# A change to a kernel

A Trainium2 kernel in Tile. Each change is traced through the code before it is run; then its result is given, and at the end why.

## The inputs

From the reference program:

~~~python
kernel_name = 'mk_pixart_seq_d1_seqx_r2_67aa4b'
~~~

The reference program's inputs, by name, type and shape:

~~~text
x: float32 [16, 1024, 512]
ctx_1024: float32 [16, 64, 512]
cond_1024: float32 [16, 512]
L0_xcond_Wq: float32 [512, 512]
L0_xcond_bq: float32 [512]
L0_xcond_Wkv: float32 [512, 1024]
L0_xcond_bkv: float32 [1024]
L0_xcond_Wp: float32 [512, 512]
L0_xcond_bp: float32 [512]
L0_xcond_Wss_q: float32 [512, 1024]
L0_xcond_bss_q: float32 [1024]
L0_xcond_Wss_kv: float32 [512, 1024]
L0_xcond_bss_kv: float32 [1024]
~~~

## The kernel

This version passes the check below.

~~~python
import math
from contextlib import ExitStack
import concourse.bass as bass
import concourse.tile as tile
from concourse import mybir
from concourse._compat import with_exitstack
from concourse.masks import make_identity
F32 = mybir.dt.float32
AF = mybir.ActivationFunctionType
ALU = mybir.AluOpType
AX = mybir.AxisListType
PSUM = bass.MemoryType.PSUM
P = 128
EPS = 1e-5
@with_exitstack
def cross_attention_block(
    ctx: ExitStack,
    tc: tile.TileContext,
    x: bass.AP,
    context: bass.AP,
    cond: bass.AP,
    w_q: bass.AP,
    b_q: bass.AP,
    w_kv: bass.AP,
    b_kv: bass.AP,
    w_p: bass.AP,
    b_p: bass.AP,
    w_ss_q: bass.AP,
    b_ss_q: bass.AP,
    w_ss_kv: bass.AP,
    b_ss_kv: bass.AP,
    out: bass.AP,
):
    nc = tc.nc
    B, LQ, H = x.shape
    LKV = context.shape[1]
    NH = 16
    DH = H // NH
    NC = H // P
    HPC = P // DH
    TB = 512
    NT = TB // P
    BPB = LQ // TB
    NB = B * BPB
    NJ = TB // 32
    HK = LKV // 2
    SCALE = 1.0 / math.sqrt(DH)
    assert H == 512 and 2 * LKV == P and BPB == 2 and NC == 4 and HPC == 4 and B == 16
    const = ctx.enter_context(tc.tile_pool(name="const", bufs=1))
    xpool = ctx.enter_context(tc.tile_pool(name="xpool", bufs=2))
    hpool = ctx.enter_context(tc.tile_pool(name="hpool", bufs=1))
    qpool = ctx.enter_context(tc.tile_pool(name="qpool", bufs=2))
    big = ctx.enter_context(tc.tile_pool(name="big", bufs=1))
    rpool = ctx.enter_context(tc.tile_pool(name="rpool", bufs=1))
    opool = ctx.enter_context(tc.tile_pool(name="opool", bufs=1))
    kvpool = ctx.enter_context(tc.tile_pool(name="kvpool", bufs=1))
    dram = ctx.enter_context(tc.tile_pool(name="dram", bufs=2, space=bass.MemoryType.DRAM))
    small = ctx.enter_context(tc.tile_pool(name="small", bufs=3))
    ps_s = ctx.enter_context(tc.tile_pool(name="ps_s", bufs=2, space=PSUM))
    ps_m = ctx.enter_context(tc.tile_pool(name="ps_m", bufs=1, space=PSUM))
    ctx.enter_context(tc.manual_schedule())
    nc.scalar.preload_act_table_set("natural_log_exp_and_others")
    ring = [0, 1, 2, 3]
    def bank(name, k=None):
        if k is None:
            k = ring.pop(0)
            ring.append(k)
        return ps_m.tile([P, TB], F32, tag=f"mm{k}", name=name)
    early = opool.tile([P, NC, TB], F32, tag="ot", name="early").rearrange("p c n -> p (c n)")
    room = [0]
    def early_tile(p, n):
        room[0] += n
        return early[:p, room[0] - n : room[0]]
    c_sb = early_tile(B, H)
    nc.sync.dma_start(c_sb, cond)
    ctx_tiles, x_tiles, r_tiles = {}, {}, {}
    def load_context(b):
        t = kvpool.tile([P, H], F32, tag="ctx", name=f"ctx_{b}")
        nc.sync.dma_start(t, context[b : b + 2].rearrange("b k h -> (b k) h"))
        ctx_tiles[b] = t
    def rows_of(a, i):
        b, s = divmod(i, BPB)
        return a[b, s * TB : (s + 1) * TB, :].rearrange("(t p) h -> p t h", p=P)
    def load_x(i):
        t = xpool.tile([P, NT, H], F32, tag="x", name=f"x_{i}")
        nc.sync.dma_start(t, rows_of(x, i))
        x_tiles[i] = t
    def load_residual(i):
        tag = "r" if i < NB - 1 else "x"
        r = xpool.tile([P, NT, H], F32, tag=tag, name=f"r_{i}")
        nc.sync.dma_start(r, rows_of(x, i))
        r_tiles[i] = r
    w_ss = {}
    def load_scale_shift(name, w):
        for j in range(2):
            t = big.tile([P, NC, H], F32, tag=f"big{len(w_ss)}", name=f"wss_{name}_{j}")
            nc.sync.dma_start(t, w[:, j * H : (j + 1) * H].rearrange("(c p) o -> p c o", p=P))
            w_ss[name, j] = t
    load_x(0)
    NBR = 6 * NC
    brow = early_tile(NBR, P)
    at = 0
    for src, n in ((b_ss_q, 2 * NC), (b_ss_kv, 2 * NC), (b_q, NC), (b_kv[0:H], NC)):
        nc.sync.dma_start(brow[at : at + n, :], src.rearrange("(r f) -> r f", f=P))
        at += n
    load_scale_shift("q", w_ss_q)
    w_q_sb = const.tile([P, NC, H], F32, name="w_q_sb")
    nc.sync.dma_start(w_q_sb, w_q.rearrange("(c p) o -> p c o", p=P))
    load_context(0)
    load_x(1)
    load_scale_shift("kv", w_ss_kv)
    w_kv_sb = const.tile([P, NC, 2 * H], F32, name="w_kv_sb")
    nc.sync.dma_start(w_kv_sb, w_kv.rearrange("(c p) o -> p c o", p=P))
    b_v_sb = const.tile([P, P], F32, name="b_v_sb")
    for c in range(NC):
        nc.sync.dma_start(
            b_v_sb[c * 32 : (c + 1) * 32, :],
            b_kv[H + c * P : H + (c + 1) * P].rearrange("(o h) -> o h", o=1).to_broadcast([32, P]),
        )
    b_p_sb = const.tile([P, H], F32, name="b_p_sb")
    w_p_sb = const.tile([P, NC, H], F32, name="w_p_sb")
    def load_projection_bias():
        nc.sync.dma_start(b_p_sb, b_p.rearrange("(o h) -> o h", o=1).to_broadcast([P, H]))
    def load_projection():
        nc.sync.dma_start(w_p_sb, w_p.rearrange("(c p) o -> p c o", p=P))
    ident = const.tile([P, P], F32, name="ident")
    make_identity(nc, ident)
    eps_sb = const.tile([P, 1], F32, name="eps_sb")
    nc.vector.memset(eps_sb, EPS)
    ln_half = const.tile([P, 1], F32, name="ln_half")
    nc.vector.memset(ln_half, -math.log(2.0))
    BW = 32
    silu_t = early_tile(P, NC * BW).rearrange("p (c b) -> p c b", c=NC)
    nc.vector.memset(silu_t, 0.0)
    pc = bank("pc")
    for c in range(NC):
        nc.tensor.transpose(
            pc[:, c * B : (c + 1) * B], c_sb[:, c * P : (c + 1) * P], ident[:B, :B]
        )
    pcv = pc[:, : NC * B].rearrange("p (c b) -> p c b", c=NC)
    den = early_tile(P, NC * B).rearrange("p (c b) -> p c b", c=NC)
    nc.scalar.activation(den, pcv, AF.Exp, scale=-1.0)
    nc.vector.tensor_scalar_add(den, den, 1.0)
    nc.vector.reciprocal(den, den)
    nc.vector.tensor_tensor(silu_t[:, :, :B], pcv, den, ALU.mult)
    bias_t = const.tile([P, NBR], F32, name="bias_t")
    bq_t = bias_t[:, 4 * NC : 5 * NC]
    bk_t = bias_t[:, 5 * NC : 6 * NC]
    def biases():
        pb = bank("pb")
        nc.tensor.transpose(pb[:, :NBR], brow, ident[:NBR, :NBR])
        nc.vector.tensor_copy(bias_t, pb[:, :NBR])
    ss, ssr = {}, {}
    def scale_shift_rows(name, h):
        pss = bank(f"pss_{name}_{h}")
        for c in range(NC):
            for p in range(NC):
                nc.tensor.matmul(
                    pss[32 * p : 32 * p + 32, :P],
                    lhsT=silu_t[:, c, :],
                    rhs=w_ss[name, h][:, c, p * P : (p + 1) * P],
                    start=(c == 0),
                    stop=(c == NC - 1),
                )
        ssr[name, h] = early_tile(P, P)
        nc.vector.tensor_copy(ssr[name, h], pss[:, :P])
    def scale_shift(name, off, h):
        pst = bank(f"pst_{name}_{h}")
        nc.tensor.transpose(pst[:, :P], ssr.pop((name, h)), ident)
        if h == 0:
            ss[name] = const.tile([P, 2 * NC, BW], F32, name=f"ss_{name}")
        at = h * NC
        t = ss[name][:, at : at + NC, :]
        nc.vector.tensor_tensor(
            t,
            pst[:, :P].rearrange("f (p b) -> f p b", p=NC),
            bias_t[:, off + at : off + at + NC].unsqueeze(2).to_broadcast([P, NC, BW]),
            ALU.add,
        )
        if h == 0:
            nc.vector.tensor_scalar_add(t, t, 1.0)
    def row_stats(mv, r):
        bs = small.tile([P, 6], F32, tag="bs", name="bs")
        nc.vector.bn_stats(bs, r)
        nc.vector.bn_aggr(mv, bs)
    def rstd_of(mv, n, tag, apart):
        most = NT + 1 if tag == "q" else 1
        rstd = small.tile([P, 2, most], F32, tag=f"rstd{tag}", name=f"rstd{tag}")
        work = small.tile([P, 4, most], F32, tag=f"work{tag}", name=f"work{tag}")
        whole, rstd, work = rstd, rstd[:, :, :n], work[:, :, :n]
        half, w, ve, minus = (work[:, k, :] for k in range(4))
        mean, var = mv[:, :, 0], mv[:, :, 1]
        nc.scalar.activation(half, var, AF.Ln, bias=eps_sb)
        nc.scalar.activation(half, half, AF.Exp, scale=-0.5, bias=ln_half)
        if apart:
            nc.scalar.activation(w, half, AF.Square, scale=2.0)
            nc.scalar.activation(ve, var, AF.Identity, bias=eps_sb)
            nc.scalar.mul(minus, mean, -1.0)
            nc.gpsimd.tensor_tensor(w, ve, w, ALU.mult)
            nc.gpsimd.tensor_scalar(w, w, -1.0, 3.0, ALU.mult, ALU.add)
            nc.gpsimd.tensor_tensor(rstd[:, 0, :], w, half, ALU.mult)
            nc.gpsimd.tensor_tensor(rstd[:, 1, :], rstd[:, 0, :], minus, ALU.mult)
        else:
            tt = nc.vector.scalar_tensor_tensor
            tt(w, half, -4.0, half, ALU.mult, ALU.mult)
            tt(w, var, EPS, w, ALU.add, ALU.mult)
            tt(rstd[:, 0, :], w, 3.0, half, ALU.add, ALU.mult)
            tt(rstd[:, 1, :], rstd[:, 0, :], -1.0, mean, ALU.mult, ALU.mult)
        return whole
    q_mv, q_rstd, kv_rstd = {}, {}, {}
    def q_stats(i, ts=range(NT), kvb=None):
        if ts[0] == 0:
            q_mv[i] = small.tile([P, NT + 1, 2], F32, tag="mvq", name=f"mvq_{i}")
        for t in ts:
            row_stats(q_mv[i][:, t, :], x_tiles[i][:, t, :])
        if kvb is not None:
            row_stats(q_mv[i][:, NT, :], ctx_tiles[kvb])
    def q_scale(i, kvb=None):
        n = NT if kvb is None else NT + 1
        q_rstd[i] = rstd_of(q_mv.pop(i)[:, :n, :], n, "q", i > 1)
        if kvb is not None:
            kv_rstd[kvb] = (q_rstd[i], NT)
    kv_mv = {}
    def kv_stats(b):
        kv_mv[b] = small.tile([P, 1, 2], F32, tag="mvk", name=f"mvk_{b}")
        row_stats(kv_mv[b][:, 0, :], ctx_tiles[b])
    def kv_scale(b):
        kv_rstd[b] = (rstd_of(kv_mv.pop(b), 1, "k", b > 0), 0)
    def normalise(dst, src, rstd, j):
        nc.scalar.activation(
            dst, src, AF.Identity, bias=rstd[:, 1, j : j + 1], scale=rstd[:, 0, j : j + 1]
        )
    def hidden(i, ts):
        for t in ts:
            normalise(x_tiles[i][:, t, :], x_tiles[i][:, t, :], q_rstd[i], t)
    def residual(i, ts=range(NT)):
        for t in ts:
            nc.gpsimd.tensor_add(r_tiles[i][:, t, :], r_tiles[i][:, t, :], b_p_sb)
    k_tiles, v_tiles, xk_tiles, hk_tiles = {}, {}, {}, {}
    def context_hidden(b):
        hk = kvpool.tile([P, H], F32, tag="hk", name=f"hk_{b}")
        normalise(hk, ctx_tiles.pop(b), *kv_rstd.pop(b))
        hk_tiles[b] = hk
    def spare(name):
        return ps_s.tile([P, 2, TB], F32, tag="s", name=name)[:, 0, :]
    def context_turned(b, pt):
        hk = hk_tiles.pop(b)
        for c in range(NC):
            nc.tensor.transpose(pt[:, c * P : (c + 1) * P], hk[:, c * P : (c + 1) * P], ident)
        xk_tiles[b] = kvpool.tile([P, NC, P], F32, tag="xk", name=f"xk_{b}")
    pkt_tiles = {}
    def context_scaled(b):
        pkt_tiles[b] = spare(f"pkt_{b}")
        context_turned(b, pkt_tiles[b])
    def by_batch(t):
        return t.rearrange("p c (j k) -> p c j k", j=2)
    def of_batches(b, at):
        t = ss["kv"][:, at : at + NC, b : b + 2]
        return t.unsqueeze(3).to_broadcast([P, NC, 2, LKV])
    def context_scale(b):
        pt = pkt_tiles.pop(b).rearrange("p (c k) -> p c k", c=NC)
        nc.vector.tensor_tensor(by_batch(xk_tiles[b]), by_batch(pt), of_batches(b, 0), ALU.mult)
    def context_shift(b):
        xk = by_batch(xk_tiles[b])
        nc.gpsimd.tensor_tensor(xk, xk, of_batches(b, NC), ALU.add)
    def context_features(b):
        pt = bank(f"pkt_{b}")
        context_turned(b, pt)
        xk = xk_tiles[b]
        sk = ss["kv"]
        for c in range(NC):
            for j in range(2):
                at = c * P + j * LKV
                nc.scalar.activation(
                    xk[:, c, j * LKV : (j + 1) * LKV],
                    pt[:, at : at + LKV],
                    AF.Identity,
                    scale=sk[:, c, b + j : b + j + 1],
                    bias=sk[:, NC + c, b + j : b + j + 1],
                )
    pk_tiles = {}
    def key_products(b, pk):
        xk = xk_tiles[b]
        pk_tiles[b] = pk
        for o in range(NC):
            for c in range(NC):
                nc.tensor.matmul(
                    pk[:, o * P : (o + 1) * P],
                    lhsT=w_kv_sb[:, c, o * P : (o + 1) * P],
                    rhs=xk[:, c, :],
                    start=(c == 0),
                    stop=(c == NC - 1),
                )
    def key_tiles(b):
        pk = pk_tiles.pop(b)
        kt = kvpool.tile([P, NC, P], F32, tag="kt", name=f"kt_{b}", bufs=2)
        nc.vector.tensor_tensor(
            kt,
            pk.rearrange("p (c k) -> p c k", c=NC),
            bk_t.unsqueeze(2).to_broadcast([P, NC, P]),
            ALU.add,
        )
        for j in range(2):
            k_tiles[b + j] = kt[:, :, j * LKV : (j + 1) * LKV]
    pv_tiles = {}
    def keys(b):
        key_products(b, bank(f"pk_{b}"))
        key_tiles(b)
    def value_products(b, pv=None):
        xk = xk_tiles.pop(b)
        pv = bank(f"pv_{b}") if pv is None else pv
        pv = pv.rearrange("p (j z f) -> p j z f", j=2, z=2)
        for j in range(2):
            for z in range(2):
                at = j * LKV + z * HK
                for k in range(NC):
                    for c in range(NC):
                        nc.tensor.matmul(
                            pv[c * 32 : (c + 1) * 32, j, z, :],
                            lhsT=xk[:, k, at : at + HK],
                            rhs=w_kv_sb[:, k, H + c * P : H + (c + 1) * P],
                            start=(k == 0),
                            stop=(k == NC - 1),
                        )
        pv_tiles[b] = pv
    def value_tiles(b):
        pv = pv_tiles.pop(b)
        for j in range(2):
            vt = kvpool.tile([P, 2, P], F32, tag="vt", name=f"vt_{b + j}", bufs=4)
            nc.vector.tensor_tensor(
                vt, pv[:, j], b_v_sb.unsqueeze(1).to_broadcast([P, 2, P]), ALU.add
            )
            v_tiles[b + j] = vt
    xt_tiles, qt_tiles, wq_tiles, ht_tiles = {}, {}, {}, {}
    bqs = const.tile([P, NC, BW], F32, name="bqs")
    bqs_rows = early_tile(P, P)
    def query_bias_rows():
        pbq = bank("pbq")
        for c in range(NC):
            for o in range(NC):
                nc.tensor.matmul(
                    pbq[32 * o : 32 * o + 32, :P],
                    lhsT=ss["q"][:, NC + c, :],
                    rhs=w_q_sb[:, c, o * P : (o + 1) * P],
                    start=(c == 0),
                    stop=(c == NC - 1),
                )
        nc.vector.tensor_copy(bqs_rows, pbq[:, :P])
    def query_bias():
        pbt = bank("pbt")
        nc.tensor.transpose(pbt[:, :P], bqs_rows, ident)
        nc.vector.tensor_tensor(
            bqs,
            pbt[:, :P].rearrange("p (o b) -> p o b", o=NC),
            bq_t.unsqueeze(2).to_broadcast([P, NC, BW]),
            ALU.add,
        )
    def query_weights(b):
        t = qpool.tile([P, NC, H], F32, tag="wq", name=f"wq_{b}")
        for c in range(NC):
            scale = ss["q"][:, c, b : b + 1]
            if b == 0 and c % 2:
                nc.vector.tensor_scalar_mul(t[:, c, :], w_q_sb[:, c, :], scale)
            else:
                nc.scalar.mul(t[:, c, :], w_q_sb[:, c, :], scale)
        wq_tiles[b] = t
    def turn(i, ts):
        if ts[0] == 0:
            ht_tiles[i] = hpool.tile([P, 4, NC, NT, 32], F32, tag="ht", name=f"ht_{i}")
        for t in ts:
            nc.vector.transpose(
                ht_tiles[i][:, :, :, t, :].rearrange("p k c b -> p c k b"),
                x_tiles[i][:, t, :].rearrange("p (c k b) -> p c k b", c=NC, k=4),
            )
        if ts[-1] == NT - 1:
            x_tiles.pop(i)
    def move(i):
        ht = ht_tiles.pop(i)
        xt = qpool.tile([P, 4, NC, NT * 32], F32, tag="xt", name=f"xt_{i}")
        for k in range(4):
            for g in range(4):
                (nc.scalar if i == 1 and k > 1 else nc.sync).dma_start(
                    xt[32 * k : 32 * k + 32, g],
                    ht[32 * g : 32 * g + 32, k].rearrange("p c t b -> p c (t b)"),
                )
        xt_tiles[i] = xt
    def first_features(ts):
        if 0 in ts:
            xt_tiles[0] = qpool.tile([P, 4, NC, P], F32, tag="xt", name="xt_0")
        for t in ts:
            pt = bank(f"pxt_{t}")
            for c in range(NC):
                nc.tensor.transpose(
                    pt[:, c * P : (c + 1) * P], x_tiles[0][:, t, c * P : (c + 1) * P], ident
                )
            dst = xt_tiles[0][:, t].rearrange("p c n -> p (c n)")
            if t % 2:
                nc.vector.tensor_copy(dst, pt)
            else:
                nc.scalar.copy(dst, pt)
        if ts[-1] == NT - 1:
            x_tiles.pop(0)
    pq_tiles = {}
    def queries(i, o, later=False):
        xt, b = xt_tiles[i], i // BPB
        w = wq_tiles.get(b, w_q_sb)
        if o == 0:
            tag = "vb" if i in (1, 3) else "qt"
            qt_tiles[i] = qpool.tile([P, NC, TB], F32, tag=tag, name=f"qt_{i}", bufs=1)
        pq = bank(f"pq_{i}_{o}")
        for c in range(NC):
            nc.tensor.matmul(
                pq.rearrange("p (g n) -> p g n", g=4),
                lhsT=w[:, c, o * P : (o + 1) * P],
                rhs=xt[:, :, c, :],
                start=(c == 0),
                stop=(c == NC - 1),
            )
        pq_tiles[i, o] = pq
        if not later:
            queried(i, o)
    def queried(i, o):
        pq, b = pq_tiles.pop((i, o)), i // BPB
        dst = qt_tiles[i][:, o, :]
        if i > 0:
            dst = dst.rearrange("p (t g b) -> p g t b", t=NT, g=4)
            pq = pq.rearrange("p (g t b) -> p g t b", g=4, t=NT)
        bias = bqs[:, o, b : b + 1] if b in wq_tiles else bq_t[:, o : o + 1]
        nc.scalar.activation(dst, pq, AF.Identity, bias=bias)
    def scale_features(i, cs=range(NC)):
        xt, b = xt_tiles[i], i // BPB
        for c in cs:
            nc.scalar.activation(
                xt[:, :, c, :],
                xt[:, :, c, :],
                AF.Identity,
                scale=ss["q"][:, c, b : b + 1],
                bias=ss["q"][:, NC + c, b : b + 1],
            )
    HO, HT, HC = H // 2, TB // 2, NC // 2
    sums_of = {}
    def query_half(m, k):
        return w_q_sb[:, k * HC : (k + 1) * HC, m * HO : (m + 1) * HO]
    def query_weight_sums():
        t = qpool.tile([P, 4, HC, HO], F32, tag="wq", name="wq_sums")
        sums_of["wq"] = t
        tt = nc.gpsimd.tensor_tensor
        tt(t[:, 0], query_half(1, 0), query_half(1, 1), ALU.add)
        tt(t[:, 1], t[:, 0], query_half(0, 0), ALU.subtract)
        tt(t[:, 2], query_half(0, 0), query_half(1, 0), ALU.subtract)
        tt(t[:, 3], query_half(0, 1), t[:, 1], ALU.subtract)
    def feature_half(i, k, n):
        return xt_tiles[i][:, 2 * n : 2 * n + 2, k * HC : (k + 1) * HC, :]
    def feature_sums(i):
        if "xt" not in sums_of:
            sums_of["xt"] = qpool.tile([P, 4, 2, HC, P], F32, tag="wq", name="xt_sums")
        t = sums_of["xt"]
        tt = nc.gpsimd.tensor_tensor
        b12 = feature_half(i, 0, 1)
        tt(t[:, 0], feature_half(i, 1, 1), b12, ALU.subtract)
        tt(b12, b12, feature_half(i, 0, 0), ALU.subtract)
        tt(t[:, 1], feature_half(i, 1, 1), b12, ALU.subtract)
        tt(t[:, 2], feature_half(i, 1, 0), t[:, 1], ALU.subtract)
    qa = {}
    def query_product(i, n):
        w, t = sums_of["wq"], sums_of["xt"]
        a, x = {
            1: (query_half(0, 0), feature_half(i, 0, 0)),
            2: (query_half(0, 1), feature_half(i, 1, 0)),
            3: (w[:, 3], feature_half(i, 1, 1)),
            4: (query_half(1, 1), t[:, 2]),
            5: (w[:, 0], feature_half(i, 0, 1)),
            6: (w[:, 1], t[:, 1]),
            7: (w[:, 2], t[:, 0]),
        }[n]
        k = 0 if n in (1, 6, 5, 3) else 1
        new = n in (1, 7)
        if new:
            qa[k] = bank(f"pq_{i}_{n}", k)
        for m in range(2):
            for c in range(HC):
                nc.tensor.matmul(
                    qa[k][:, m * HT : (m + 1) * HT].rearrange("p (g n) -> p g n", g=2),
                    lhsT=a[:, c, m * P : (m + 1) * P],
                    rhs=x[:, :, c, :],
                    start=new and m == 0 and c == 0,
                    stop=c == HC - 1,
                    skip_group_check=True,
                )
    def query_seed(i):
        qa[1] = bank(f"pq_{i}_2", 1)
        nc.scalar.copy(qa[1], qa[0])
    def query_places(i, n, k, m):
        pq = qa[k][:, m % 2 * HT : (m % 2 + 1) * HT]
        dst = qt_tiles[i][:, m, :].rearrange("p (t g b) -> p g t b", t=NT, g=4)
        return (
            pq.rearrange("p (g t b) -> p g t b", g=2, t=NT),
            dst[:, 2 * n : 2 * n + 2],
        )
    def query_out(i, n):
        k, m, h = {2: (1, 0, 0), 6: (0, 1, 0), 7: (1, 1, 1), 3: (0, 0, 1)}[n]
        if n == 2:
            qt_tiles[i] = qpool.tile([P, NC, TB], F32, tag="qt", name=f"qt_{i}", bufs=1)
        for o in (2 * m, 2 * m + 1):
            src, dst = query_places(i, h, k, o)
            nc.scalar.activation(dst, src, AF.Identity, bias=bq_t[:, o : o + 1])
    def query_added(i, n):
        k, h = {5: (0, 1), 4: (1, 0)}[n]
        for o in (2, 3):
            src, dst = query_places(i, h, k, o)
            nc.vector.tensor_tensor(dst, src, dst, ALU.add)
    s_tiles, m_tiles = {}, {}
    def scores(i, z, crossed=False):
        kt, qt = k_tiles[i // BPB], qt_tiles[i]
        pss = [ps_s.tile([P, 2, TB], F32, tag="s", name=f"ps_{i}_{z}_{e}") for e in range(2)]
        for r in range(HPC):
            rows = slice(32 * r, 32 * r + 32)
            for c in range(NC):
                nc.tensor.matmul(
                    pss[r // 2][32 * c : 32 * c + 32, r % 2, :],
                    lhsT=kt[rows, c, z * HK : (z + 1) * HK],
                    rhs=qt[rows, c, :],
                    start=True,
                    stop=True,
                )
        if z == 0:
            m_tiles[i] = small.tile([P, 2, HPC, NJ], F32, tag="m2", name=f"m2_{i}")
        s_sb = big.tile([P, HPC, TB], F32, tag=f"big{i % 2 * 2 + z}", name=f"s_{i}_{z}")
        def maximum(e):
            nc.vector.tensor_reduce(
                m_tiles[i][:, z, 2 * e : 2 * e + 2, :],
                pss[e].rearrange("p r (j a) -> p r j a", a=32),
                AX.X,
                ALU.max,
                apply_transpose=True,
            )
        def copied(e):
            nc.scalar.copy(s_sb[:, 2 * e : 2 * e + 2, :], pss[e])
        for step in (
            ((maximum, 0), (copied, 1), (maximum, 1), (copied, 0))
            if crossed
            else ((maximum, 0), (copied, 0), (maximum, 1), (copied, 1))
        ):
            step[0](step[1])
        s_tiles[i, z] = s_sb
    def both(dst, src, op):
        nc.vector.tensor_reduce(dst, src.rearrange("p z r j -> p (r j) z"), AX.X, op)
    def spread(i, src, name, other=False):
        if other:
            t = qpool.tile([P, 4, NC, NT * 32], F32, tag="xt", name=name)
            t = t.rearrange("p g c n -> p (g c n)")
        else:
            t = rpool.tile([P, HPC * TB], F32, tag="spread", name=name)
        nc.vector.transpose(t, src.unsqueeze(2).to_broadcast([P, HPC * NJ, 32]))
        return t.rearrange("p (r q) -> p r q", r=HPC)
    mb_tiles = {}
    def maxima(i):
        m = small.tile([P, HPC * NJ], F32, tag="m", name=f"m_{i}")
        both(m, m_tiles.pop(i), ALU.max)
        mb_tiles[i] = spread(i, m, f"mb_{i}", other=i == NB - 1)
    def subtract(i, eng=nc.gpsimd, zs=(0, 1)):
        for z in zs:
            eng.tensor_tensor(s_tiles[i, z], s_tiles[i, z], mb_tiles[i], ALU.subtract)
    l_tiles = {}
    def weights(i, z):
        p = s_tiles[i, z]
        nc.scalar.activation(p, p, AF.Exp, scale=SCALE)
    def sums(i, z):
        if z == 0:
            l_tiles[i] = small.tile([P, 2, HPC, NJ], F32, tag="l2", name=f"l2_{i}")
        nc.vector.tensor_reduce(
            l_tiles[i][:, z],
            s_tiles[i, z].rearrange("p r (j a) -> p r j a", a=32),
            AX.X,
            ALU.add,
            apply_transpose=True,
        )
    vb_tiles = {}
    def inverse(i):
        v = small.tile([P, HPC * NJ], F32, tag="v", name=f"v_{i}")
        both(v, l_tiles.pop(i), ALU.add)
        nc.vector.reciprocal(v, v)
        vb_tiles[i] = spread(i, v, f"vb_{i}", other=i in (1, NB - 1))
    def divide(i, eng=nc.gpsimd):
        vb = vb_tiles.pop(i)
        for z in range(2):
            eng.tensor_tensor(s_tiles[i, z], s_tiles[i, z], vb, ALU.mult)
    sum_tiles, lt_tiles, vt_rows = {}, {}, {}
    def total(i):
        t = big.tile([P, HPC, TB], F32, tag=f"big{(i + 1) % 2 * 2}", name=f"sum_{i}")
        nc.gpsimd.tensor_tensor(t, s_tiles[i, 0], s_tiles[i, 1], ALU.add)
        sum_tiles[i] = t
    def row_total(i):
        lt_tiles[i] = small.tile([P, HPC, NJ], F32, tag="lt", name=f"lt_{i}")
        nc.vector.tensor_reduce(
            lt_tiles[i],
            sum_tiles.pop(i).rearrange("p r (j a) -> p r j a", a=32),
            AX.X,
            ALU.add,
            apply_transpose=True,
        )
    def inverse_rows(i):
        lt = lt_tiles.pop(i)
        nc.vector.reciprocal(lt, lt)
        v = small.tile([P, NC, NJ], F32, tag="vr", name=f"vr_{i}")
        d = dram.tile([NC, 32, HPC, NJ], F32, tag="lt", name=f"ltd_{i}")
        nc.sync.dma_start(d.rearrange("c a r j -> (c a) r j"), lt)
        for r in range(HPC):
            nc.sync.dma_start(v[32 * r : 32 * r + 32], d[:, :, r, :].rearrange("c a j -> a c j"))
        vt_rows[i] = v
    def spread_rows(i):
        v = vt_rows.pop(i).rearrange("p c j -> p (c j)")
        t = qpool.tile([P, NC, TB], F32, tag="vb", name=f"vb_{i}", bufs=1)
        nc.vector.transpose(
            t.rearrange("p c q -> p (c q)"), v.unsqueeze(2).to_broadcast([P, NC * NJ, 32])
        )
        vb_tiles[i] = t
    def divided(i):
        vb = vb_tiles.pop(i)
        ot_tiles[i] = opool.tile([P, NC, TB], F32, tag="ot", name=f"ot_{i}")
        for e in range(2):
            cs = slice(2 * e, 2 * e + 2)
            nc.vector.tensor_tensor(ot_tiles[i][:, cs, :], po_tiles[i][e], vb[:, cs, :], ALU.mult)
    po_tiles, ot_tiles = {}, {}
    def mix(i, apart=True):
        vt = v_tiles[i // BPB]
        if apart:
            pairs = [ps_s.tile([P, 2, TB], F32, tag="s", name=f"po_{i}_{e}") for e in range(2)]
            po = [pairs[c // 2][:, c % 2, :] for c in range(NC)]
            po_tiles[i] = pairs
        else:
            po = [bank(f"po_{i}_{c}") for c in range(NC)]
            po_tiles[i] = po
        for z in range(2):
            p = s_tiles.pop((i, z))
            for c in range(NC):
                rows = slice(32 * c, 32 * c + 32)
                for r in range(HPC):
                    nc.tensor.matmul(
                        po[c][32 * r : 32 * r + 32, :],
                        lhsT=vt[rows, z, 32 * r : 32 * r + 32],
                        rhs=p[rows, r, :],
                        start=(z == 0),
                        stop=(z == 1),
                    )
    def mixed(i, es=(0, 1)):
        if es[0] == 0:
            if i == NB - 2:
                ot = hpool.tile([P, 4, NC, NT, 32], F32, tag="ht", name=f"ot_{i}")
                ot_tiles[i] = ot.rearrange("p k c t b -> p k (c t b)")
            else:
                ot_tiles[i] = opool.tile([P, NC, TB], F32, tag="ot", name=f"ot_{i}")
        n = NC // len(po_tiles[i])
        for e in es:
            for c in range(2 * e, 2 * e + 2, n):
                dst = ot_tiles[i][:, c : c + n, :] if n > 1 else ot_tiles[i][:, c, :]
                nc.scalar.copy(dst, po_tiles[i][c // n])
    pp_tiles = {}
    def project(i, t, later=False):
        pp = bank(f"pp_{i}_{t}")
        for c in range(NC):
            nc.tensor.matmul(
                pp,
                lhsT=ot_tiles[i][:, c, t * P : (t + 1) * P],
                rhs=w_p_sb[:, c, :],
                start=(c == 0),
                stop=(c == NC - 1),
            )
        pp_tiles[i, t] = pp
        if not later:
            projected(i, t)
    def projected(i, t):
        r = r_tiles[i]
        nc.vector.tensor_add(r[:, t, :], pp_tiles.pop((i, t)), r[:, t, :])
        nc.sync.dma_start(rows_of(out, i)[:, t, :], r[:, t, :])
        if t == NT - 1:
            r_tiles.pop(i)
    WT = const.tile([P, 4, HC, HO], F32, name="WT")
    def half_weights(k, o):
        return w_p_sb[:, k * HC : (k + 1) * HC, o * HO : (o + 1) * HO]
    def weight_sums():
        tt = nc.gpsimd.tensor_tensor
        tt(WT[:, 0], half_weights(0, 1), half_weights(1, 1), ALU.add)
        tt(WT[:, 1], WT[:, 0], half_weights(0, 0), ALU.subtract)
        tt(WT[:, 2], half_weights(0, 0), half_weights(0, 1), ALU.subtract)
        tt(WT[:, 3], half_weights(1, 0), WT[:, 1], ALU.subtract)
        tt(b_diff, b_second, b_first, ALU.subtract)
    b_first, b_second = b_p_sb[:, :HO], b_p_sb[:, HO:]
    b_diff = const.tile([P, HO], F32, name="b_diff")
    acc = {}
    def biased(i, k):
        acc[k] = bank(f"pp_{i}_{k}", k)
        b = b_first if k == 2 else b_diff
        b = b.unsqueeze(1).to_broadcast([P, 2, HO])
        nc.scalar.copy(acc[k].rearrange("p (t h) -> p t h", t=2), b)
    s1_tiles, s2_tiles = {}, {}
    def half_rows(i, m, k):
        return ot_tiles[i][:, k * HC : (k + 1) * HC, m * HT : (m + 1) * HT]
    def row_sums(i, n):
        tt = nc.gpsimd.tensor_tensor
        if n == 0:
            s1_tiles[i] = opool.tile([P, HC, HT], F32, tag="s1", name=f"s1_{i}")
            tt(s1_tiles[i], half_rows(i, 1, 0), half_rows(i, 0, 0), ALU.subtract)
            tt(half_rows(i, 1, 0), half_rows(i, 1, 1), half_rows(i, 1, 0), ALU.subtract)
        else:
            s2_tiles[i] = opool.tile([P, HC, HT], F32, tag="s2", name=f"s2_{i}")
            tt(s2_tiles[i], half_rows(i, 1, 1), s1_tiles[i], ALU.subtract)
            tt(half_rows(i, 0, 1), half_rows(i, 0, 1), s2_tiles[i], ALU.subtract)
    def product(i, n):
        rows, cols = {
            1: (lambda: half_rows(i, 0, 0), half_weights(0, 0)),
            2: (lambda: half_rows(i, 0, 1), half_weights(1, 0)),
            3: (lambda: half_rows(i, 1, 1), WT[:, 3]),
            4: (lambda: half_rows(i, 0, 1), half_weights(1, 1)),
            5: (lambda: s1_tiles.pop(i), WT[:, 0]),
            6: (lambda: s2_tiles.pop(i), WT[:, 1]),
            7: (lambda: half_rows(i, 1, 0), WT[:, 2]),
        }[n]
        rows = rows()
        k = 2 if n in (1, 6, 5, 3) else 3
        if n == 2:
            acc[k] = bank(f"pp_{i}_{n}", k)
        for t in range(2):
            for c in range(HC):
                nc.tensor.matmul(
                    acc[k][:, t * HO : (t + 1) * HO],
                    lhsT=rows[:, c, t * P : (t + 1) * P],
                    rhs=cols[:, c, :],
                    start=n == 2 and t == 0 and c == 0,
                    stop=c == HC - 1,
                    skip_group_check=True,
                )
    def added(i, n):
        m, o = {1: (0, 0), 2: (0, 0), 6: (0, 1), 7: (1, 1), 5: (1, 1), 4: (0, 1), 3: (1, 0)}[n]
        r = r_tiles[i][:, 2 * m : 2 * m + 2, o * HO : (o + 1) * HO]
        k = 2 if n in (1, 6, 5, 3) else 3
        nc.vector.tensor_add(r, acc[k].rearrange("p (t h) -> p t h", t=2), r)
        if n in (3, 4):
            nc.sync.dma_start(
                rows_of(out, i)[:, 2 * m : 2 * m + 2, :], r_tiles[i][:, 2 * m : 2 * m + 2, :]
            )
        if n == 3:
            r_tiles.pop(i)
    q_stats(0)
    q_scale(0)
    hidden(0, range(NT))
    biases()
    scale_shift_rows("q", 0)
    first_features((0, 1))
    scale_shift("q", 0, 0)
    scale_shift_rows("q", 1)
    first_features((2,))
    scale_shift("q", 0, 1)
    first_features((3,))
    query_weights(0)
    query_bias_rows()
    kv_stats(0)
    kv_scale(0)
    queries(0, 0, later=True)
    context_hidden(0)
    query_bias()
    queried(0, 0)
    q_stats(1)
    q_scale(1)
    hidden(1, (0, 1))
    queries(0, 1)
    hidden(1, (2, 3))
    load_x(2)
    load_residual(0)
    load_projection_bias()
    for h in range(2):
        scale_shift_rows("kv", h)
    turn(1, range(NT))
    move(1)
    load_projection()
    load_x(3)
    queries(0, 2)
    for h in range(2):
        scale_shift("kv", 2 * NC, h)
    context_features(0)
    q_stats(2)
    q_scale(2)
    queries(0, 3)
    keys(0)
    hidden(2, range(NT))
    scores(0, 0)
    turn(2, range(NT))
    move(2)
    load_context(2)
    load_x(4)
    load_residual(1)
    residual(0)
    value_products(0)
    scores(0, 1)
    maxima(0)
    subtract(0, nc.vector, (0,))
    value_tiles(0)
    subtract(0, nc.vector, (1,))
    queries(1, 0)
    query_weights(1)
    queries(1, 1)
    weights(0, 0)
    queries(1, 2)
    weights(0, 1)
    sums(0, 0)
    queries(1, 3)
    query_weight_sums()
    sums(0, 1)
    inverse(0)
    divide(0)
    scores(1, 0)
    queries(2, 0)
    q_stats(3)
    queries(2, 1)
    q_scale(3)
    scores(1, 1)
    maxima(1)
    subtract(1)
    queries(2, 2)
    hidden(3, (0, 1))
    mix(0, apart=False)
    mixed(0)
    hidden(3, (2, 3))
    queries(2, 3)
    turn(3, range(NT))
    move(3)
    kv_stats(2)
    q_stats(4)
    project(0, 0)
    weights(1, 0)
    sums(1, 0)
    project(0, 1)
    weights(1, 1)
    residual(1)
    load_x(5)
    q_scale(4)
    kv_scale(2)
    scores(2, 0)
    sums(1, 1)
    inverse(1)
    divide(1)
    project(0, 2)
    context_hidden(2)
    hidden(4, (0, 1))
    scores(2, 1)
    maxima(2)
    subtract(2)
    weight_sums()
    hidden(4, (2, 3))
    project(0, 3)
    queries(3, 0)
    queries(3, 1)
    queries(3, 2)
    turn(4, range(NT))
    load_residual(2)
    move(4)
    mix(1)
    mixed(1)
    q_stats(5)
    weights(2, 0)
    queries(3, 3)
    project(1, 0)
    sums(2, 0)
    weights(2, 1)
    project(1, 1)
    sums(2, 1)
    inverse(2)
    divide(2)
    q_scale(5)
    context_features(2)
    scale_features(4)
    project(1, 2)
    load_x(6)
    scores(3, 0, crossed=True)
    project(1, 3)
    ring[:] = [0, 1]
    scores(3, 1)
    maxima(3)
    subtract(3)
    queries(4, 0)
    load_residual(3)
    hidden(5, (0, 1))
    biased(2, 2)
    mix(2)
    mixed(2)
    hidden(5, (2, 3))
    q_stats(6)
    turn(5, range(NT))
    move(5)
    q_scale(6)
    row_sums(2, 0)
    load_x(7)
    queries(4, 1)
    product(2, 1)
    added(2, 1)
    product(2, 2)
    weights(3, 0)
    added(2, 2)
    biased(2, 3)
    weights(3, 1)
    total(3)
    queries(4, 2)
    keys(2)
    hidden(6, range(NT))
    scale_features(5)
    row_sums(2, 1)
    turn(6, range(NT))
    load_x(8)
    product(2, 7)
    q_stats(7)
    value_products(2)
    value_tiles(2)
    row_total(3)
    inverse_rows(3)
    queries(4, 3)
    feature_sums(5)
    move(6)
    q_scale(7)
    for i in range(4, NB - 2):
        a, b, n, f = i - 1, i - 2, i + 1, i + 2
        kvb = i // 4 * 2 + 2
        kv = i % 4 if kvb < B else None
        if kv == 0:
            load_context(kvb)
        scores(i, 0, crossed=True)
        product(b, 6)
        added(b, 6)
        query_product(n, 1)
        query_seed(n)
        added(b, 7)
        scores(i, 1)
        product(b, 5)
        added(b, 5)
        maxima(i)
        subtract(i)
        product(b, 4)
        if i + 3 < NB:
            hidden(i + 3, (0, 1, 2))
        query_product(n, 2)
        query_out(n, 2)
        product(b, 3)
        spread_rows(a)
        if i + 3 < NB:
            hidden(i + 3, (3,))
        added(b, 4)
        added(b, 3)
        biased(a, 2)
        load_residual(i)
        mix(a)
        divided(a)
        row_sums(a, 0)
        query_product(n, 6)
        weights(i, 0)
        query_out(n, 6)
        if kv == 1:
            context_hidden(kvb)
        scale_features(f, (0, 1))
        product(a, 1)
        if i + 4 < NB:
            q_stats(i + 4, (0,))
        added(a, 1)
        product(a, 2)
        if i + 4 < NB:
            q_stats(i + 4, (1,))
        added(a, 2)
        weights(i, 1)
        total(i)
        query_product(n, 7)
        query_out(n, 7)
        biased(a, 3)
        scale_features(f, (2, 3))
        row_sums(a, 1)
        if kv == 1:
            context_scaled(kvb)
        if kv == 2:
            key_products(kvb, spare(f"pk_{kvb}"))
        if kv == 3:
            value_products(kvb, spare(f"pv_{kvb}"))
        if i + 3 < NB:
            turn(i + 3, range(NT))
        if i + 5 < NB:
            load_x(i + 5)
        elif i == NB - 3:
            load_residual(NB - 1)
        query_product(n, 5)
        query_added(n, 5)
        if i + 4 < NB:
            q_stats(i + 4, (2,))
        if kv == 1:
            context_scale(kvb)
        if kv == 2:
            key_tiles(kvb)
        if kv == 3:
            value_tiles(kvb)
        query_product(n, 4)
        query_added(n, 4)
        if i + 4 < NB:
            q_stats(i + 4, (3,), kvb=kvb if kv == 0 else None)
        query_product(n, 3)
        query_out(n, 3)
        if f < NB - 1:
            feature_sums(f)
        else:
            residual(i)
        product(a, 7)
        row_total(i)
        inverse_rows(i)
        if i + 3 < NB:
            move(i + 3)
        if i + 4 < NB:
            q_scale(i + 4, kvb=kvb if kv == 0 else None)
        if kv == 1:
            context_shift(kvb)
    y, z = NB - 2, NB - 1
    residual(z)
    scores(y, 0, crossed=True)
    product(y - 2, 6)
    added(y - 2, 6)
    added(y - 2, 7)
    scores(y, 1)
    product(y - 2, 5)
    added(y - 2, 5)
    maxima(y)
    subtract(y, nc.vector)
    queries(z, 0)
    product(y - 2, 4)
    product(y - 2, 3)
    spread_rows(y - 1)
    added(y - 2, 4)
    added(y - 2, 3)
    ring[:] = [1, 2, 3, 0]
    load_residual(y)
    mix(y - 1)
    divided(y - 1)
    weights(y, 0)
    queries(z, 1)
    sums(y, 0)
    weights(y, 1)
    residual(y)
    queries(z, 2)
    sums(y, 1)
    queries(z, 3)
    inverse(y)
    divide(y)
    scores(z, 0)
    project(y - 1, 0)
    scores(z, 1)
    maxima(z)
    project(y - 1, 1)
    subtract(z, nc.vector)
    project(y - 1, 2, later=True)
    mix(y)
    weights(z, 0)
    mixed(y, (0,))
    weights(z, 1)
    mixed(y, (1,))
    sums(z, 0)
    projected(y - 1, 2)
    sums(z, 1)
    inverse(z)
    divide(z, nc.vector)
    project(y - 1, 3)
    project(y, 0)
    project(y, 1)
    project(y, 2)
    mix(z)
    mixed(z)
    project(y, 3)
    for t in range(NT):
        project(z, t)
_INS = [
    "x",
    "ctx_1024",
    "cond_1024",
    "L0_xcond_Wq",
    "L0_xcond_bq",
    "L0_xcond_Wkv",
    "L0_xcond_bkv",
    "L0_xcond_Wp",
    "L0_xcond_bp",
    "L0_xcond_Wss_q",
    "L0_xcond_bss_q",
    "L0_xcond_Wss_kv",
    "L0_xcond_bss_kv",
]
_OUTS = [((16, 1024, 512), "float32")]
def kernel(**inputs):
    import numpy as _np
    import concourse.bacc as _bacc
    import concourse.tile as _tile
    from concourse import mybir as _mybir
    from concourse.bass_utils import run_bass_kernel_spmd as _run
    nc = _bacc.Bacc("TRN2", target_bir_lowering=False, num_devices=1)
    arrays, args = {}, []
    for name in _INS:
        a = _np.ascontiguousarray(inputs[name])
        arrays[f"in_{name}_dram"] = a
        args.append(nc.dram_tensor(f"in_{name}_dram", a.shape, _mybir.dt.from_np(a.dtype), kind="ExternalInput").ap())
    for i, (shape, dtype) in enumerate(_OUTS):
        dt = _mybir.dt.from_np(_np.dtype(dtype))
        args.append(nc.dram_tensor(f"out_{i}_dram", shape, dt, kind="ExternalOutput").ap())
    with _tile.TileContext(nc) as tc:
        cross_attention_block(tc, *args)
    r = _run(nc, [arrays], core_ids=[0])
    return r.results[0]["out_0_dram"]
~~~

## The check

Each version is built for the chip and then run in the instruction-level simulator with its race detector on. The run must end, and the outputs must be finite and agree with the reference within bounds. A version can fail by a data race, a semaphore race, a deadlock, NaN or inf, wrong values, a read of memory that it has not written, or a refusal by the build. The simulator fills memory that was never written with NaN and refuses most reads of bytes that still belong to an earlier tile. Tile gives a tile its slot at its first write; tiles of one tag take their slots in the order in which the code first writes them, while other ready work may be reordered; a deadlock over slots is found when the kernel is built. The race detector takes semaphore waits and drains, with what follows from them, as order. Queue order serves between TensorE's matmuls and transposes, except in the row-tile case below; on another engine it does not order a compute instruction's write after an earlier compute instruction's read, whatever the distance. It also counts as data races, when nothing orders them, two engines on one PSUM bank and 32-partition quadrant, reads included; two matmuls from different row tiles of one tiling mode into one bank and quadrant; and two Pool instructions in which different Q7 cores both read or both write the same 16 partitions, the cores being counted from each operand's start partition. A wait on an engine's compute instruction covers its earlier compute instructions. Most reads of SBUF or PSUM bytes last written under another tensor's name are refused, padding included.

## Change 1, to the kernel above

~~~diff
--- before.py
+++ after.py
@@ -82,7 +82,7 @@
         b, s = divmod(i, BPB)
         return a[b, s * TB : (s + 1) * TB, :].rearrange("(t p) h -> p t h", p=P)
     def load_x(i):
-        t = xpool.tile([P, NT, H], F32, tag="x", name=f"x_{i}")
+        t = xpool.tile([P, NT, H], F32, tag="r" if i == 3 else "x", name=f"x_{i}")
         nc.sync.dma_start(t, rows_of(x, i))
         x_tiles[i] = t
     def load_residual(i):
@@ -112,11 +112,10 @@
     w_kv_sb = const.tile([P, NC, 2 * H], F32, name="w_kv_sb")
     nc.sync.dma_start(w_kv_sb, w_kv.rearrange("(c p) o -> p c o", p=P))
     b_v_sb = const.tile([P, P], F32, name="b_v_sb")
-    for c in range(NC):
-        nc.sync.dma_start(
-            b_v_sb[c * 32 : (c + 1) * 32, :],
-            b_kv[H + c * P : H + (c + 1) * P].rearrange("(o h) -> o h", o=1).to_broadcast([32, P]),
-        )
+    def load_value_bias():
+        for c in range(NC):
+            b = b_kv[H + c * P : H + (c + 1) * P].rearrange("(o h) -> o h", o=1)
+            nc.sync.dma_start(b_v_sb[c * 32 : (c + 1) * 32, :], b.to_broadcast([32, P]))
     b_p_sb = const.tile([P, H], F32, name="b_p_sb")
     w_p_sb = const.tile([P, NC, H], F32, name="w_p_sb")
     def load_projection_bias():
@@ -217,7 +216,7 @@
             row_stats(q_mv[i][:, NT, :], ctx_tiles[kvb])
     def q_scale(i, kvb=None):
         n = NT if kvb is None else NT + 1
-        q_rstd[i] = rstd_of(q_mv.pop(i)[:, :n, :], n, "q", i > 1)
+        q_rstd[i] = rstd_of(q_mv.pop(i)[:, :n, :], n, "q", i > 3)
         if kvb is not None:
             kv_rstd[kvb] = (q_rstd[i], NT)
     kv_mv = {}
@@ -366,7 +365,8 @@
         wq_tiles[b] = t
     def turn(i, ts):
         if ts[0] == 0:
-            ht_tiles[i] = hpool.tile([P, 4, NC, NT, 32], F32, tag="ht", name=f"ht_{i}")
+            pool, tag = (big, "big2") if i == 2 else (hpool, "ht")
+            ht_tiles[i] = pool.tile([P, 4, NC, NT, 32], F32, tag=tag, name=f"ht_{i}")
         for t in ts:
             nc.vector.transpose(
                 ht_tiles[i][:, :, :, t, :].rearrange("p k c b -> p c k b"),
@@ -379,7 +379,7 @@
         xt = qpool.tile([P, 4, NC, NT * 32], F32, tag="xt", name=f"xt_{i}")
         for k in range(4):
             for g in range(4):
-                (nc.scalar if i == 1 and k > 1 else nc.sync).dma_start(
+                (nc.gpsimd if i < 4 and k % 2 else nc.sync).dma_start(
                     xt[32 * k : 32 * k + 32, g],
                     ht[32 * g : 32 * g + 32, k].rearrange("p c t b -> p c (t b)"),
                 )
@@ -405,7 +405,7 @@
         xt, b = xt_tiles[i], i // BPB
         w = wq_tiles.get(b, w_q_sb)
         if o == 0:
-            tag = "vb" if i in (1, 3) else "qt"
+            tag = "vb" if i == 1 else "qt"
             qt_tiles[i] = qpool.tile([P, NC, TB], F32, tag=tag, name=f"qt_{i}", bufs=1)
         pq = bank(f"pq_{i}_{o}")
         for c in range(NC):
@@ -580,7 +580,7 @@
         v = small.tile([P, HPC * NJ], F32, tag="v", name=f"v_{i}")
         both(v, l_tiles.pop(i), ALU.add)
         nc.vector.reciprocal(v, v)
-        vb_tiles[i] = spread(i, v, f"vb_{i}", other=i in (1, NB - 1))
+        vb_tiles[i] = spread(i, v, f"vb_{i}", other=i == NB - 1)
     def divide(i, eng=nc.gpsimd):
         vb = vb_tiles.pop(i)
         for z in range(2):
@@ -599,6 +599,9 @@
             ALU.add,
             apply_transpose=True,
         )
+    def halves_total(i):
+        lt_tiles[i] = small.tile([P, HPC, NJ], F32, tag="lt", name=f"lt_{i}")
+        both(lt_tiles[i].rearrange("p r j -> p (r j)"), l_tiles.pop(i), ALU.add)
     def inverse_rows(i):
         lt = lt_tiles.pop(i)
         nc.vector.reciprocal(lt, lt)
@@ -754,6 +757,9 @@
     first_features((3,))
     query_weights(0)
     query_bias_rows()
+    load_x(2)
+    load_value_bias()
+    load_x(3)
     kv_stats(0)
     kv_scale(0)
     queries(0, 0, later=True)
@@ -765,15 +771,12 @@
     hidden(1, (0, 1))
     queries(0, 1)
     hidden(1, (2, 3))
-    load_x(2)
-    load_residual(0)
-    load_projection_bias()
     for h in range(2):
         scale_shift_rows("kv", h)
     turn(1, range(NT))
     move(1)
     load_projection()
-    load_x(3)
+    load_projection_bias()
     queries(0, 2)
     for h in range(2):
         scale_shift("kv", 2 * NC, h)
@@ -781,139 +784,180 @@
     q_stats(2)
     q_scale(2)
     queries(0, 3)
-    keys(0)
+    key_products(0, bank("pk_0"))
     hidden(2, range(NT))
-    scores(0, 0)
-    turn(2, range(NT))
+    q_stats(3)
+    turn(2, (0,))
+    key_tiles(0)
+    turn(2, (1, 2, 3))
     move(2)
+    load_x(4)
+    load_residual(0)
     load_context(2)
-    load_x(4)
-    load_residual(1)
-    residual(0)
+    q_scale(3)
+    hidden(3, range(NT))
     value_products(0)
+    value_tiles(0)
+    scores(0, 0, crossed=True)
+    queries(1, 0)
+    turn(3, (0, 1))
     scores(0, 1)
     maxima(0)
-    subtract(0, nc.vector, (0,))
-    value_tiles(0)
-    subtract(0, nc.vector, (1,))
-    queries(1, 0)
+    turn(3, (2, 3))
+    subtract(0, nc.vector)
+    queries(1, 1)
     query_weights(1)
-    queries(1, 1)
+    weight_sums()
+    queries(1, 2)
     weights(0, 0)
-    queries(1, 2)
+    queries(1, 3)
+    move(3)
+    load_x(5)
+    load_residual(1)
     weights(0, 1)
+    query_weight_sums()
+    ring[:] = [0, 1]
     sums(0, 0)
-    queries(1, 3)
-    query_weight_sums()
+    scores(1, 0, crossed=True)
     sums(0, 1)
-    inverse(0)
-    divide(0)
-    scores(1, 0)
+    halves_total(0)
+    inverse_rows(0)
     queries(2, 0)
-    q_stats(3)
-    queries(2, 1)
-    q_scale(3)
     scores(1, 1)
     maxima(1)
     subtract(1)
+    queries(2, 1)
     queries(2, 2)
-    hidden(3, (0, 1))
-    mix(0, apart=False)
-    mixed(0)
-    hidden(3, (2, 3))
+    biased(0, 2)
+    mix(0)
+    spread_rows(0)
+    divided(0)
+    weights(1, 0)
     queries(2, 3)
-    turn(3, range(NT))
-    move(3)
-    kv_stats(2)
-    q_stats(4)
-    project(0, 0)
-    weights(1, 0)
+    weights(1, 1)
+    row_sums(0, 0)
+    q_stats(4, kvb=2)
+    q_scale(4, kvb=2)
+    row_sums(0, 1)
+    product(0, 1)
+    added(0, 1)
     sums(1, 0)
-    project(0, 1)
-    weights(1, 1)
-    residual(1)
-    load_x(5)
-    q_scale(4)
-    kv_scale(2)
-    scores(2, 0)
+    product(0, 2)
+    added(0, 2)
+    scores(2, 0, crossed=True)
+    biased(0, 3)
+    hidden(4, (0, 1))
+    queries(3, 0, later=True)
     sums(1, 1)
-    inverse(1)
-    divide(1)
-    project(0, 2)
-    context_hidden(2)
-    hidden(4, (0, 1))
+    halves_total(1)
+    inverse_rows(1)
     scores(2, 1)
+    queried(3, 0)
+    hidden(4, (2, 3))
     maxima(2)
     subtract(2)
-    weight_sums()
-    hidden(4, (2, 3))
-    project(0, 3)
-    queries(3, 0)
+    product(0, 7)
     queries(3, 1)
+    turn(4, range(NT))
+    move(4)
+    load_x(6)
+    added(0, 7)
+    mix(1)
+    product(0, 6)
+    added(0, 6)
+    spread_rows(1)
+    divided(1)
+    context_hidden(2)
     queries(3, 2)
-    turn(4, range(NT))
+    weights(2, 0)
+    product(0, 5)
+    added(0, 5)
+    q_stats(5)
+    product(0, 4)
+    added(0, 4)
+    product(0, 3)
+    added(0, 3)
     load_residual(2)
-    move(4)
-    mix(1)
-    mixed(1)
-    q_stats(5)
-    weights(2, 0)
+    biased(1, 2)
+    row_sums(1, 0)
     queries(3, 3)
-    project(1, 0)
-    sums(2, 0)
     weights(2, 1)
-    project(1, 1)
-    sums(2, 1)
-    inverse(2)
-    divide(2)
+    total(2)
     q_scale(5)
+    row_sums(1, 1)
     context_features(2)
     scale_features(4)
-    project(1, 2)
-    load_x(6)
+    product(1, 1)
+    added(1, 1)
+    product(1, 2)
+    added(1, 2)
+    biased(1, 3)
+    feature_sums(4)
+    row_total(2)
+    inverse_rows(2)
     scores(3, 0, crossed=True)
-    project(1, 3)
-    ring[:] = [0, 1]
+    product(1, 7)
+    query_product(4, 1)
+    query_seed(4)
+    added(1, 7)
     scores(3, 1)
+    hidden(5, (0, 1, 2))
+    product(1, 6)
+    added(1, 6)
     maxima(3)
     subtract(3)
-    queries(4, 0)
+    query_product(4, 2)
+    query_out(4, 2)
+    product(1, 5)
+    added(1, 5)
+    product(1, 4)
+    product(1, 3)
+    hidden(5, (3,))
+    spread_rows(2)
+    added(1, 4)
+    added(1, 3)
+    biased(2, 2)
     load_residual(3)
-    hidden(5, (0, 1))
-    biased(2, 2)
     mix(2)
-    mixed(2)
-    hidden(5, (2, 3))
-    q_stats(6)
+    divided(2)
+    row_sums(2, 0)
     turn(5, range(NT))
     move(5)
-    q_scale(6)
-    row_sums(2, 0)
     load_x(7)
-    queries(4, 1)
+    query_product(4, 6)
+    weights(3, 0)
+    query_out(4, 6)
+    q_stats(6)
     product(2, 1)
     added(2, 1)
     product(2, 2)
-    weights(3, 0)
     added(2, 2)
-    biased(2, 3)
+    q_scale(6)
     weights(3, 1)
     total(3)
-    queries(4, 2)
-    keys(2)
+    query_product(4, 7)
+    query_out(4, 7)
+    biased(2, 3)
+    row_sums(2, 1)
+    key_products(2, spare("pk_2"))
     hidden(6, range(NT))
-    scale_features(5)
-    row_sums(2, 1)
+    query_product(4, 5)
+    query_added(4, 5)
+    key_tiles(2)
     turn(6, range(NT))
     load_x(8)
+    query_product(4, 4)
+    query_added(4, 4)
+    scale_features(5)
+    value_products(2, spare("pv_2"))
+    q_stats(7)
+    value_tiles(2)
+    query_product(4, 3)
+    query_out(4, 3)
+    feature_sums(5)
     product(2, 7)
-    q_stats(7)
-    value_products(2)
-    value_tiles(2)
     row_total(3)
     inverse_rows(3)
-    queries(4, 3)
-    feature_sums(5)
     move(6)
     q_scale(7)
     for i in range(4, NB - 2):
~~~

### Trace

1. The hunks, in diff order.
 - `load_x`: x_3 moves to tag "r" of `xpool` (bufs=2).
 - `b_v_sb` load becomes `load_value_bias()`, called later.
 - `q_scale`: `apart` becomes `i > 3`, so the DVE form serves i = 2 and 3.
 - `turn`: ht_2 goes to `big`, tag "big2".
 - `move`: for i < 4 and odd k the DMAs issue from `nc.gpsimd`; none from `nc.scalar`.
 - `queries`: qt_3 goes to tag "qt" (bufs=1); only qt_1 stays in "vb".
 - `inverse`: vb_1 no longer uses tag "xt".
 - New `halves_total`: fills `lt_tiles[i]` from `l_tiles`.
 - Prologue: loads are moved. Blocks 0 and 1 leave `residual`/`project` for `biased`/`product`/`added` (PSUM banks mm2, mm3). Block 4 leaves `queries` for `query_product` (mm0, mm1). Blocks 0 to 2 use `spread_rows`/`divided`, whose ot tile has tag "ot" of `opool` (bufs=1).

2. `xpool`, tag "x": x_0, x_1, x_2, x_4, x_5, x_6, x_7, x_8. x_2 takes x_0's slot, and `load_x(2)` follows `first_features((3,))`. x_4 follows `turn(1)`, x_5 follows `turn(2)`, x_6 follows `turn(4)`, x_7 follows `turn(5)`, x_8 follows `turn(6)`. Each release is written above the load that needs it. Closed.

3. `xpool`, tag "r": x_3, r_0, r_1, r_2, r_3, r_4. `load_residual(1)` needs x_3 released, and `turn(3, (2, 3))` stands above it. `load_residual(2)` needs r_0, whose last user `added(0, 3)` is just above. `load_residual(3)` follows `added(1, 3)`; r_4 in the loop follows `added(b, 3)` with b = 2. Closed.

4. Does ht_2 fit "big2", and is that slot free? It holds 4·4·4·32 = 2048 fp32 per partition, the same as `[P, NC, H]`. The former holder wss_kv_0 is last read by `scale_shift_rows("kv", 0)`, above `turn(2, (0,))`. The next holder, s_1_0, comes after `move(2)`. Then sum_2 takes big2 after `mix(1)`, and s_3_0 follows `row_total(2)`. sum_3 takes big0 after `mix(2)`. Closed.

5. DMA issued from Pool in `move`: both sides are SBUF, fp32, with no transpose flag and no cast, and partitions come from dim 0 (`32 * k : 32 * k + 32`). The Trainium skill allows a plain copy from GpSimd. Source ht_i is written by `turn` under that name. Legal.

6. Moved loads: `load_value_bias()` stands before `value_tiles(0)`. `load_projection()` and `load_projection_bias()` stand before `weight_sums()`, which reads `w_p_sb` and `b_p_sb`. With `residual(0)` and `residual(1)` gone, is the projection bias lost? `biased(i, 2)` and `biased(i, 3)` seed it for i = 0 and 1, as they do for the loop's blocks. Closed.

7. `halves_total`: destination `[P, 64]`, source viewed `p (r j) z` = [P, 64, 2] by `both`. `inverse_rows` reads `lt_tiles[i]` next. Shapes agree.

8. "qt" (bufs=1): qt_0, qt_2, qt_3, qt_4. `queried(2, 0)` follows `scores(0, 1)`. `queries(3, 0, later=True)` delays the first write of qt_3 to `queried(3, 0)`, which is placed below `scores(2, 1)`. `query_out(4, 2)` follows `scores(3, 1)`. "vb": qt_1 is last read by `scores(1, 1)`, above `spread_rows(0)`; vb_1 follows `divided(0)`. Closed.

9. "wq" (bufs=2): wq_0, wq_1, wq_sums, xt_sums. `query_weight_sums()` follows `queries(1, 3)`, the last reader of wq_0. `feature_sums(4)` follows `queries(3, 3)`. "xt": xt_4 after `queries(2, 3)`, xt_5 after `queries(3, 3)`, xt_6 after `query_product(4, 3)`. Closed.

10. PSUM ring [0, 1]: pq_3_0 sits in mm0 until `queried(3, 0)`; the next user of mm0 is `queries(3, 2)`, below it. Banks 2 and 3 serve only `biased` and `product` from there on. Closed.

11. "ot" (bufs=1, no override in `divided`): early, ot_0, ot_1, ot_2. The early tile's last reads are in the kv `scale_shift` calls, well above `divided(0)`. Is ot_0 finished when ot_1 is first written? The printed order is `mix(1)`, `product(0, 6)`, `added(0, 6)`, `spread_rows(1)`, `divided(1)`, `context_hidden(2)`, `queries(3, 2)`, `weights(2, 0)`, `product(0, 5)`, `added(0, 5)`, `q_stats(5)`, `product(0, 4)`, `added(0, 4)`, `product(0, 3)`.

12. Entry 4 of `product` is `half_rows(i, 0, 1)`, that is `ot_tiles[0][:, 2:4, 0:256]`. Entry 3 is `half_rows(i, 1, 1)`, that is `ot_tiles[0][:, 2:4, 256:512]`. Both read ot_0, and both stand below `divided(1)`, whose first write asks for the only "ot" slot. So that slot is released only after `product(0, 3)`.

13. Can TensorE reach `product(0, 3)` while VectorE is stopped at `divided(1)`? `product(0, 5)` writes `acc[2]`, read before by `added(0, 6)`, which stands above `divided(1)`, so it can run. `product(0, 4)` writes `acc[3]`, read by `added(0, 7)`, also above. `product(0, 3)` writes `acc[2]` again and must follow `added(0, 5)`'s read of it. `added(0, 5)` is a VectorE `tensor_add`, written below `divided(1)`. The chain is: `divided(1)` waits for the release of ot_0, that needs `product(0, 3)`, that needs `added(0, 5)`, and that sits behind `divided(1)` on VectorE's FIFO queue.

14. Could the scheduler let `added(0, 5)` pass `divided(1)`? The kernel enters `tc.manual_schedule()`, which by its name keeps the written order; its body is not printed. The `later=True` in step 8 is arranged for exactly such an order. The steady loop writes `product(b, 4)` and `product(b, 3)` above `mix(a)` and `divided(a)`, so it lacks this cycle. The later prologue blocks do so too: `product(1, 3)` is above `divided(2)`.

15. The rest: "s1" and "s2" for block 1 are written after `product(0, 5)` and `product(0, 6)`. `small` tags have three slots, and rstd of block 4 is read by `context_hidden(2)` before `q_scale(7)` needs its slot. `key_products(2, spare("pk_2"))` takes a ps_s slot after `divided(2)`. No second fault appears.

16. Forecast: the single "ot" slot is asked for by `divided(1)` while two readers of ot_0, and the VectorE add that one of them needs, are still to come. In the written order this is a closed cycle over a slot, met when the kernel is built and before any simulated value. The remaining doubt is whether the scheduler would reorder VectorE work around it.

Verdict before the run: it deadlocks (chance of passing: 6 in 100).

### Result

The version deadlocked.

~~~text
DeadlockException: Deadlock detected!
Tile ot_1_1040 (needed by I-1041, InstTensorTensor from kernel.py::626) is waiting for a slot of tag 'ot' of pool 'opool' (bufs=1); all of that tag's slots are held by ot_0_830.
Tile pp_1_2_1084 (needed by I-1085, InstTensorCopy from kernel.py::698) is waiting for a slot of tag 'mm2' of pool 'ps_m' (bufs=1); all of that tag's slots are held by pp_0_2_792.
If the tiles on a line above must be live at the same time, raise bufs= for their tag or give some of them another tag.
  line 1146, in kernel: with _tile.TileContext(nc) as tc:
~~~

## Trying a fix

Steps 11 to 13 found it: `ot_1_1040` waits at `divided(1)` for `ot_0_830`; `pp_1_2_1084`, from `biased(1, 2)`, is stuck behind `pp_0_2_792`. Also mended: `row_sums(0, 1)` and `row_sums(1, 1)` overwrite `half_rows(i, 0, 1)` before `product(i, 2)` reads it, which gives wrong values.

~~~diff
--- before.py
+++ after.py
@@ -839,9 +839,9 @@
     q_stats(4, kvb=2)
     q_scale(4, kvb=2)
-    row_sums(0, 1)
     product(0, 1)
     added(0, 1)
     sums(1, 0)
     product(0, 2)
+    row_sums(0, 1)
     added(0, 2)
     scores(2, 0, crossed=True)
@@ -867,5 +867,4 @@
     added(0, 6)
     spread_rows(1)
-    divided(1)
     context_hidden(2)
     queries(3, 2)
@@ -877,4 +876,5 @@
     added(0, 4)
     product(0, 3)
+    divided(1)
     added(0, 3)
     load_residual(2)
@@ -885,5 +885,4 @@
     total(2)
     q_scale(5)
-    row_sums(1, 1)
     context_features(2)
     scale_features(4)
@@ -891,4 +890,5 @@
     added(1, 1)
     product(1, 2)
+    row_sums(1, 1)
     added(1, 2)
     biased(1, 3)
~~~

All readers of ot_0 now stand above `divided(1)`, so its slot can be released. The `ps_s` pair of `mix(1)` is held longer, but `scores(3, 0)` comes below. Both second row sums follow product 2 and precede products 6 and 4, as in the loop. Before the first seed, `queries(1, 3)` set all columns of mm2. No added memory is needed; a further hidden fault among the moved calls remains the main risk. Chance of passing: 86 in 100.

The patched version passed the check.

The pass confirms that no slot cycle is left and that all values agree; the patched version was not run on a chip. The patch cures the fault and keeps the change's new schedule. It gives up only the early places of `divided(1)`, ahead of block 0's last products, and of the two `row_sums(i, 1)` calls, which were wrong where they stood. By the code, moving `mix(1)` and `spread_rows(1)` down with `divided(1)` would also serve. No run tested the `row_sums` hunks alone, so they are not proven separately.

## Why change 1 failed

The rule that decides is Tile's slot rule, given with the check: a tile needs a free slot at its first write. With bufs=1, every reader of the old tile, and each step that those readers wait for, has to be able to run before that write. Before the change `mixed(1)` stood below `project(0, 3)`, the last reader of `ot_0`.

The second fault, read from the code, has its own rule: an in-place update stays below the last reader of the original value. The kernel before the change kept it in block 2, with `row_sums(2, 1)` below `product(2, 2)`.

On a chip. The build stops while the instructions are being ordered, so no program exists and nothing reaches a chip.

The trace in hindsight. Step 13 decided it, with steps 11 and 12.

Step 15 is false: "No second fault appears". `row_sums(i, 1)` overwrites `half_rows(i, 0, 1)` with itself minus `s2_tiles[i]`, and `product(i, 2)` needs the original. The failing version has this order wrong for blocks 0 and 1; by the code their outputs would be wrong, but no run shows it, since the build stopped first. The patched version puts the order right for both. The last sentence of step 10 is too wide: banks 2 and 3 serve only `biased` and `product` up to the tail, where `ring[:] = [1, 2, 3, 0]` gives them to `queries` and `project` as well.

Step 14 rested on the name of `manual_schedule()`, whose body is not printed. The deadlock is consistent with its reading that VectorE work did not pass `divided(1)`.

To carry over. When calls of a software-pipelined block are re-interleaved over a bufs=1 tag in written order, check that no reader of the old tile, and no step that such a reader waits for, is held behind the new tile's first write, be it in that write's engine queue or through a wait on it. A reader on another engine may stand below the write if nothing that it needs is held so, as `product(0, 4)` does here. Check also that an in-place update stays below the last reader of the original value.
